# TensorE issue order in `attention` and `project`: next-batch transposes and key/value projections against previous-batch second-layer work

A Trainium2 kernel in raw Bass, reviewed for correctness before it was run.

## The reference

~~~python
import numpy as np
import jax
import jax.numpy as jnp
def _softmax(x, axis=-1):
    return jax.nn.softmax(x, axis=axis)
def _gelu(x):
    return jax.nn.gelu(x, approximate=True)
def _silu(x):
    return jax.nn.silu(x)
def _sigmoid(x):
    return jax.nn.sigmoid(x)
def _layernorm(x, axis=-1, eps=1e-05):
    m = jnp.mean(x, axis=axis, keepdims=True)
    v = jnp.var(x, axis=axis, keepdims=True)
    return (x - m) / jnp.sqrt(v + eps)
def _scatter_add(tgt, idx, src, axis=0):
    return tgt.at[idx].add(src)
def _segment_sum(src, seg, n):
    return jax.ops.segment_sum(src, seg, n)
kernel_name = 'mk_conv_preact_d2_conv_nhwc1024_r4_ba72b6'
def setup_inputs(seed: int=0):
    np.random.seed(seed)
    _w = jnp.asarray
    def _rec_inputs():
        import jax
        import jax.numpy as jnp
        _gk = jax.random.key(seed)
        x = -0.000125 + 0.9999 * jax.random.normal(jax.random.fold_in(_gk, 1), (8, 16, 16, 256), jnp.float32)
        return x
    x = _rec_inputs()
    def _L0_conv_setup():
        import jax, jax.numpy as jnp
        import numpy as np
        HEADS = 16
        def _self_attention(x, w_qkv, w_out, heads):
            b, t, d = x.shape
            dh = d // heads
            qkv = x @ w_qkv
            q, k, v = jnp.split(qkv, 3, axis=-1)
            split = lambda z: z.reshape(b, t, heads, dh).transpose(0, 2, 1, 3)
            q, k, v = (split(q), split(k), split(v))
            dots = jnp.einsum('bhie,bhje->bhij', q, k) * d ** (-0.5)
            out = jnp.einsum('bhij,bhje->bhie', dots, v)
            out = out.transpose(0, 2, 1, 3).reshape(b, t, d)
            return out @ w_out
        key = jax.random.key(seed)
        ks = jax.random.split(key, 5)
        B, H, W, D = (8, 16, 16, 256)
        s = D ** (-0.5)
        return {'x': jax.random.normal(ks[0], (B, H, W, D), jnp.float32), 'w_qkv0': jax.random.normal(ks[1], (D, 3 * D), jnp.float32) * s, 'w_out0': jax.random.normal(ks[2], (D, D), jnp.float32) * s, 'w_qkv1': jax.random.normal(ks[3], (D, 3 * D), jnp.float32) * s, 'w_out1': jax.random.normal(ks[4], (D, D), jnp.float32) * s}
    _L0_conv_all = _L0_conv_setup()
    _L0_conv_in = {k: v for k, v in _L0_conv_all.items() if k in ('w_qkv0', 'w_out0', 'w_qkv1', 'w_out1')}
    del _L0_conv_all
    def _L1_conv_setup():
        import jax, jax.numpy as jnp
        import numpy as np
        B, H, W, D = (8, 16, 16, 256)
        def _dist(n, dtype):
            i = jnp.arange(n)
            return jnp.square(i[:, None] - i[None, :]).astype(dtype)
        key = jax.random.key(seed)
        ks = jax.random.split(key, 10)
        s = 0.02
        return {'x': jax.random.normal(ks[0], (B, H, W, D), dtype=jnp.float32), 'Wq': jax.random.normal(ks[1], (D, D), dtype=jnp.float32) * s, 'bq': jnp.zeros((D,), dtype=jnp.float32), 'Wk': jax.random.normal(ks[2], (D, D), dtype=jnp.float32) * s, 'bk': jnp.zeros((D,), dtype=jnp.float32), 'Wv': jax.random.normal(ks[3], (D, D), dtype=jnp.float32) * s, 'bv': jnp.zeros((D,), dtype=jnp.float32), 'Wo': jax.random.normal(ks[4], (D, D), dtype=jnp.float32) * s, 'bo': jnp.zeros((D,), dtype=jnp.float32), 'sigma': jnp.ones((1,), dtype=jnp.float32)}
    _L1_conv_all = _L1_conv_setup()
    _L1_conv_in = {k: v for k, v in _L1_conv_all.items() if k in ('Wq', 'bq', 'Wk', 'bk', 'Wv', 'bv', 'Wo', 'bo', 'sigma')}
    del _L1_conv_all
    return {'x': x, 'L0_conv_w_qkv0': _L0_conv_in['w_qkv0'], 'L0_conv_w_out0': _L0_conv_in['w_out0'], 'L0_conv_w_qkv1': _L0_conv_in['w_qkv1'], 'L0_conv_w_out1': _L0_conv_in['w_out1'], 'L1_conv_Wq': _L1_conv_in['Wq'], 'L1_conv_bq': _L1_conv_in['bq'], 'L1_conv_Wk': _L1_conv_in['Wk'], 'L1_conv_bk': _L1_conv_in['bk'], 'L1_conv_Wv': _L1_conv_in['Wv'], 'L1_conv_bv': _L1_conv_in['bv'], 'L1_conv_Wo': _L1_conv_in['Wo'], 'L1_conv_bo': _L1_conv_in['bo'], 'L1_conv_sigma': _L1_conv_in['sigma']}
def reference(x, L0_conv_w_qkv0, L0_conv_w_out0, L0_conv_w_qkv1, L0_conv_w_out1, L1_conv_Wq, L1_conv_bq, L1_conv_Wk, L1_conv_bk, L1_conv_Wv, L1_conv_bv, L1_conv_Wo, L1_conv_bo, L1_conv_sigma):
    import jax
    import jax.numpy as jnp
    def _L0_conv_ref(x, w_qkv0, w_out0, w_qkv1, w_out1):
        import jax, jax.numpy as jnp
        import numpy as np
        HEADS = 16
        def _self_attention(x, w_qkv, w_out, heads):
            b, t, d = x.shape
            dh = d // heads
            qkv = x @ w_qkv
            q, k, v = jnp.split(qkv, 3, axis=-1)
            split = lambda z: z.reshape(b, t, heads, dh).transpose(0, 2, 1, 3)
            q, k, v = (split(q), split(k), split(v))
            dots = jnp.einsum('bhie,bhje->bhij', q, k) * d ** (-0.5)
            out = jnp.einsum('bhij,bhje->bhie', dots, v)
            out = out.transpose(0, 2, 1, 3).reshape(b, t, d)
            return out @ w_out
        b, hh, ww, d = x.shape
        xh = x.transpose(0, 2, 1, 3).reshape(b * ww, hh, d)
        oh = _self_attention(xh, w_qkv0, w_out0, HEADS)
        oh = oh.reshape(b, ww, hh, d).transpose(0, 2, 1, 3)
        xw = x.reshape(b * hh, ww, d)
        ow = _self_attention(xw, w_qkv1, w_out1, HEADS)
        ow = ow.reshape(b, hh, ww, d)
        return oh + ow
    def _L1_conv_ref(x, Wq, bq, Wk, bk, Wv, bv, Wo, bo, sigma):
        import jax, jax.numpy as jnp
        import numpy as np
        B, H, W, D = (8, 16, 16, 256)
        def _dist(n, dtype):
            i = jnp.arange(n)
            return jnp.square(i[:, None] - i[None, :]).astype(dtype)
        b, h, w, d = x.shape
        gw = 1.0 / (2.0 * jnp.square(sigma))
        q = jnp.einsum('bhwd,ed->bhwe', x, Wq) + bq
        k = jnp.einsum('bhwd,ed->bhwe', x, Wk) + bk
        v = jnp.einsum('bhwd,ed->bhwe', x, Wv) + bv
        r_qk = jnp.einsum('bhwd,bhkd->bhwk', q, k) - gw[0] * _dist(w, x.dtype)
        r_attn = jax.nn.softmax(r_qk, axis=-1)
        r_out = jnp.einsum('bhwk,bhkd->bhwd', r_attn, v)
        c_qk = jnp.einsum('bhwd,bgwd->bwhg', q, k) - gw[0] * _dist(h, x.dtype)
        c_attn = jax.nn.softmax(c_qk, axis=-1)
        c_out = jnp.einsum('bwhg,bgwd->bhwd', c_attn, v)
        out = r_out + c_out
        return jnp.einsum('bhwd,ed->bhwe', out, Wo) + bo
    def _gn(v, G=32, eps=1e-05):
        B_, H_, W_, C_ = v.shape
        g = v.reshape(B_, H_, W_, G, C_ // G)
        m = jnp.mean(g, axis=(1, 2, 4), keepdims=True)
        s = jnp.var(g, axis=(1, 2, 4), keepdims=True)
        return ((g - m) / jnp.sqrt(s + eps)).reshape(v.shape)
    def _ln_c(v, eps=1e-06):
        m = jnp.mean(v, axis=-1, keepdims=True)
        s = jnp.var(v, axis=-1, keepdims=True)
        return (v - m) / jnp.sqrt(s + eps)
    def _ln_t(v, eps=1e-05):
        m = jnp.mean(v, axis=-1, keepdims=True)
        s = jnp.var(v, axis=-1, keepdims=True)
        return (v - m) / jnp.sqrt(s + eps)
    def _to_tokens(v):
        B_, H_, W_, C_ = v.shape
        return v.reshape(B_, H_ * W_, C_)
    def _from_tokens(t, like):
        return t.reshape(like.shape)
    x = x + _L0_conv_ref(_gn(x), L0_conv_w_qkv0, L0_conv_w_out0, L0_conv_w_qkv1, L0_conv_w_out1)
    x = x + _L1_conv_ref(_gn(x), L1_conv_Wq, L1_conv_bq, L1_conv_Wk, L1_conv_bk, L1_conv_Wv, L1_conv_bv, L1_conv_Wo, L1_conv_bo, L1_conv_sigma)
    return x
_drawn_inputs = setup_inputs
def setup_inputs(seed=0):
    import zlib
    import numpy as np
    out = dict(_drawn_inputs(seed))
    spreads = {'L1_conv_bq': (0.0, 0.448),
     'L1_conv_bk': (0.0, 0.8),
     'L1_conv_bv': (0.0, 0.1),
     'L1_conv_bo': (0.0, 0.1)}
    factors = {}
    for name, (base, spread) in spreads.items():
        noise = np.random.default_rng([zlib.crc32(name.encode()), seed]).standard_normal(out[name].shape)
        drawn = base * np.exp(spread * noise) if base else spread * noise
        out[name] = jnp.asarray(drawn.astype(out[name].dtype))
    for name, factor in factors.items():
        out[name] = (out[name] * factor).astype(out[name].dtype)
    return out
~~~

## The kernel before

This version passed the check below.

Parts that the change does not touch are left out, as marked.

~~~python
import concourse.bass as bass
from concourse import mybir
from contextlib import ExitStack
FP32 = mybir.dt.float32
FP32R = mybir.dt.float32r
INT32 = mybir.dt.int32
ALU = mybir.AluOpType
ACT = mybir.ActivationFunctionType
AX = mybir.AxisListType
BATCHES, SIDE, DIM = 8, 16, 256
TOKENS = SIDE * SIDE
P = 128
TT = TOKENS // P
CC = DIM // P
HEAD = 16
GROUP = 8
EPS = 1e-5
QUAD = 32
QUADS = P // QUAD
ACT_KV = 3
TILES = 2 * TT
PAIR = 32
PAIRS = P // PAIR
FOUR = 2 * PAIR
HALVES = P // FOUR
SEQS = P // SIDE
FAR = 1.0e30
def tile_of(n):
    return 1 - n // TT, n % TT
def build(nc, x, w_qkv0, w_out0, w_qkv1, w_out1, wq, bq, wk, bk, wv, bv, wo, bo, sigma, out):
    with ExitStack() as ctx:
        def sb(name, shape, dt=FP32):
            return ctx.enter_context(nc.sbuf_tensor(name, shape, dt))
        def sem(name):
            return ctx.enter_context(nc.semaphore(name))
# ... lines 36 to 117 left out
        bank = [ctx.enter_context(nc.psum_tensor(f"bank{i}", [P, 512], FP32)) for i in range(8)]
# ... lines 119 to 548 left out
                                         wqkv_hi[:, axis, :, 0:DIM].bitcast(FP32), ALU.mult, ALU.subtract)
                dve.tensor_tensor(wqkv_lo[:, axis, :, DIM:3 * DIM], wqkv_in[:, axis, :, DIM:3 * DIM],
                                  wqkv_hi[:, axis, :, DIM:3 * DIM].bitcast(FP32), ALU.subtract).then_inc(w_split, 1)
            low_qkv(1)
            low_qkv(0)
            dve.wait_ge(w_hi_done, 3)
            dve.tensor_tensor(wout_lo[:, :, :, :].rearrange("p a c n -> p (a c n)"), wout_in[:, :, :, :].rearrange("p a c n -> p (a c n)"),
                              wout_hi[:, :, :, :].rearrange("p a c n -> p (a c n)").bitcast(FP32), ALU.subtract).then_inc(w_split, 1)
            dve.wait_ge(bias_loaded, 5 * 16)
            dve.memset(scratch[:, 0, 0:P], 1.0).then_inc(bias_step, 1)
            dve.wait_ge(bias_step, 1)
            for c in range(CC):
                dve.tensor_scalar(bq_rep[:, c, :], scratch[:, 0, 0:P], bias_in[:, 0, c:c + 1], None, ALU.mult)
                last = dve.tensor_scalar(bv2_rep[:, c, :], scratch[:, 0, 0:P], bias_in[:, 2, c:c + 1], 2.0, ALU.mult, ALU.mult)
            last.then_inc(bias_step, 1)
            const(dve.tensor_tensor(neg_gw[:, :], sig[:, :], sig[:, :], ALU.mult))
            const(dve.tensor_scalar(neg_gw[:, :], neg_gw[:, :], -2.0, None, ALU.mult))
            dve.reciprocal(neg_gw[:, :], neg_gw[:, :])
            for t in range(TT):
                last = dve.tensor_scalar(hcol[:, t:t + 1], pi[:, 1:2], float(t * SIDE // TT), None, ALU.add)
            const(last)
            masks = [(row_mask[:, :], P, 2, pi[:, 2:3], 1, pi[:, 1:2])]
            masks += [(col_mask[:, t, :], TOKENS, 1, hcol[:, t:t + 1], 2, pi[:, 2:3]) for t in range(TT)]
            for mask, width, along, mine, across, same in masks:
                inside, dist = scratch[:, 0, 0:width], scratch[:, 1, 0:width]
                dve.tensor_scalar(dist, ji[:, along, 0:width], mine, None, ALU.subtract)
                const(dve.tensor_scalar(inside, ji[:, across, 0:width], same, None, ALU.is_equal))
                const(dve.tensor_tensor(dist, dist, inside, ALU.mult))
                const(dve.tensor_tensor(dist, dist, dist, ALU.mult))
                dve.tensor_scalar(inside, inside, -1.0, FAR, ALU.add, ALU.mult)
                const(dve.tensor_scalar(dist, dist, neg_gw[:, :], None, ALU.mult))
                const(dve.tensor_tensor(mask, dist, inside, ALU.add))
            take_kv(0, 3)
            dve.wait_ge(wot_ready, 1)
            dve.tensor_copy(wo_t[:, :, :].rearrange("p c n -> p (c n)"), trans_bank[:, :]).then_inc(wot_done, 1)
            for i, (lo, hi, src) in enumerate(((g_lo, g_hi, y_bank), (wvo_lo, wvo_hi, kv_bank[1]))):
                dve.wait_ge(fold_hi_done, i + 1)
                dve.tensor_tensor(lo[:, :, :].rearrange("p c n -> p (c n)"), src[:, :],
                                  hi[:, :, :].rearrange("p c n -> p (c n)").bitcast(FP32), ALU.subtract).then_inc(fold_split, 1)
            dve.wait_ge(fold_ready, 3)
            dve.tensor_copy(r_col[:, :], stat_bank[:, 8:8 + CC])
            dve.tensor_copy(c1[:, :], stat_bank[:, 10:10 + CC]).then_inc(bias_step, 1)
            dve.tensor_copy(s0[:, :], stat_bank[:, 12:13]).then_inc(bias_step, 1)
            dve.tensor_tensor(bias_out[:, :], kv_bank[0][:, 0:DIM], bo_row[:, :], ALU.add).then_inc(bias_step, 1)
            attention(0, False, True)
            project(0, True)
            with dve.Fori(1, BATCHES - 1) as b:
                attention(b, True, True)
                project(b, True)
            attention(BATCHES - 1, True, False)
            project(BATCHES - 1, False)
            low_t(BATCHES - 1)
            take_row_term(BATCHES - 1)
            logits(BATCHES - 1)
            maxima(BATCHES - 1)
            low_values(BATCHES - 1)
            split_attn(BATCHES - 1)
            final_sum(BATCHES - 1)
        @block.tensor
        def _(pe):
            def product(dst, pairs, first=True, final=True):
                passes = [(a, b) for (a_hi, a_lo), (b_hi, b_lo) in pairs
                          for a, b in ((a_hi, b_hi), (a_hi, b_lo), (a_lo, b_hi))]
                for i, (a, b) in enumerate(passes):
                    last = pe.matmul(dst, a, b, start=(first and i == 0), stop=(final and i == len(passes) - 1))
                return last
            def transpose_tokens(src):
                for c in range(CC):
                    for t in range(TT):
                        last = pe.transpose(trans_bank[:, c * TOKENS + t * P:c * TOKENS + (t + 1) * P],
                                            src[:, t, c * P:(c + 1) * P], ident[:, :])
                return last
            def group_mean(k, b):
                pe.wait_ge(stat_in[k], 2 * b + 1)
                pe.matmul(stat_bank[:, 0:CC], group_avg[:, :], mv[k][:, :, 0], start=True, stop=True).then_inc(stat_sum[k], 1)
            def group_variance(k, b):
                pe.wait_ge(stat_in[k], 2 * b + 2)
                pe.matmul(stat_bank[:, CC:2 * CC], group_avg[:, :], shift[k][:, 0, :], start=True, stop=True).then_inc(stat_sum[k], 1)
            def project_kv(b, i):
                axis, t = tile_of(i)
                if i == 0:
                    pe.wait_ge(xn_split[0], b + 1)
                if i == 1:
                    pe.wait_ge(o_done, TILES * b)
                if i == TT:
                    pe.wait_ge(turned, b + 1)
                hi, lo = (xt_hi, xt_lo) if axis == 0 else (xn_hi[0], xn_lo[0])
                product(proj_bank[i][:, :],
                        [((hi[:, c, t * P:(t + 1) * P], lo[:, c, t * P:(t + 1) * P]),
                          (wqkv_hi[:, axis, c, DIM:3 * DIM], wqkv_lo[:, axis, c, DIM:3 * DIM])) for c in range(CC)]
                        ).then_inc(kv_proj, 1)
            def project_q(b, i):
                axis = 1 - i
                hi, lo = (xt_hi, xt_lo) if axis == 0 else (xn_hi[0], xn_lo[0])
                pe.wait_ge(kv_act, ACT_KV * b + 2 + i)
                for m in range(CC):
                    last = product(q_bank[i][:, m * TOKENS:(m + 1) * TOKENS],
                                   [((wqkv_hi[:, axis, c, m * P:(m + 1) * P], wqkv_lo[:, axis, c, m * P:(m + 1) * P]),
                                     (hi[:, c, :], lo[:, c, :])) for c in range(CC)])
                last.then_inc(q_proj, 1)
            def carry():
                pe.sem_inc(pe_waited, 1)
            def key_value(b, n):
                axis, t = tile_of(n)
                if t == 0:
                    pe.wait_ge(kv_act, ACT_KV * b + (ACT_KV if axis == 0 else TT))
                    if axis == 0:
                        pe.wait_ge(kv_dve, b + 1)
                    pe.wait_ge(v_placed[axis], 16 * SEQS * (b + 1))
                if n >= 2:
                    pe.wait_ge(kv_masked, TILES * b + n - 1)
                carry()
                for c in range(CC):
                    for pair in range(PAIRS):
                        channels = slice(c * P + pair * PAIR, c * P + (pair + 1) * PAIR)
                        last = pe.matmul(kv_bank[n % 2][pair * PAIR:(pair + 1) * PAIR, c * TOKENS:(c + 1) * TOKENS],
                                         k_v[:, axis, t, 0, channels], v_wide[:, axis, t, :, channels], start=True, stop=True)
                last.then_inc(kv_ready, 1)
            def queries(b, n):
                axis, t = tile_of(n)
                pe.wait_ge(kv_masked, TILES * b + n + 1)
                if n == 0:
                    pe.wait_ge(q_taken, 2 * (b + 1))
                else:
                    pe.wait_ge(o_done, TILES * b + n)
                carry()
                for r in range(HALVES):
                    rows = slice(FOUR * r, FOUR * (r + 1))
                    for c in range(CC):
                        for quad in range(QUADS):
                            first = t * P + quad * QUAD
                            last = pe.matmul(qkv_bank[r][quad * QUAD:(quad + 1) * QUAD, c * 2 * FOUR:(c + 1) * 2 * FOUR],
                                             q[rows, axis, c, first:first + QUAD],
                                             kv[rows, n % 2, c, 2 * quad:2 * quad + 2, :, :], start=True, stop=True)
                last.then_inc(o_ready, 1)
            def transpose_output(b, axis):
                pe.wait_ge(o_done, TILES * b + TT * (2 - axis))
                pe.wait_ge(kv_masked, TILES * b + 4 - axis)
                for c in range(CC):
                    for t in range(TT):
                        last = pe.transpose(ot_bank[1 - axis][:, c * TOKENS + t * P:c * TOKENS + (t + 1) * P],
                                            o_tok[:, axis, t, c * P:(c + 1) * P], ident[:, :])
                last.then_inc(ot_ready, 1)
            def project_out(b, axis):
                pe.wait_ge(o_lo_done, 2 * b + 2 - axis)
                if axis == 1:
                    pe.wait_ge(logits_done, b)
                for t in range(TT):
                    last = product(y_bank[:, t * DIM:(t + 1) * DIM],
                                   [((o_hi[:, axis, c, t * P:(t + 1) * P], o_lo[:, axis, c, t * P:(t + 1) * P]),
                                     (wout_hi[:, axis, c, :], wout_lo[:, axis, c, :])) for c in range(CC)],
                                   first=(axis == 1 and t == 0), final=(axis == 0 and t == TT - 1))
                if axis == 0:
                    last.then_inc(y_ready, 1)
            def project_t(b):
                pe.wait_ge(xn_split[1], b + 1)
                for m in range(CC):
                    last = product(t_bank[:, m * TOKENS:(m + 1) * TOKENS],
                                   [((g_hi[:, c, m * P:(m + 1) * P], g_lo[:, c, m * P:(m + 1) * P]),
                                     (xn_hi[1][:, c, :], xn_lo[1][:, c, :])) for c in range(CC)])
                last.then_inc(t_ready, 1)
            def project_row(b):
                for t in range(TT):
                    for c in range(CC):
                        last = pe.matmul(stat_bank[:, 2 * CC + t:2 * CC + t + 1], xn[1][:, c, t * P:(t + 1) * P],
                                         r_col[:, c:c + 1], start=(c == 0), stop=(c == CC - 1))
                last.then_inc(row_ready, 1)
            def project_values(b):
                for t in range(TT):
                    last = product(vp_bank[:, t * DIM:(t + 1) * DIM],
                                   [((xn_hi[1][:, c, t * P:(t + 1) * P], xn_lo[1][:, c, t * P:(t + 1) * P]),
                                     (wvo_hi[:, c, :], wvo_lo[:, c, :])) for c in range(CC)])
                last.then_inc(vp_ready, 1)
            def scores(b):
                pe.wait_ge(t_lo_done, b + 1)
                for t in range(TT):
                    last = product(s_bank[:, t * TOKENS:(t + 1) * TOKENS],
                                   [((t_hi[:, c, t * P:(t + 1) * P], t_lo[:, c, t * P:(t + 1) * P]),
                                     (xn_hi[1][:, c, :], xn_lo[1][:, c, :])) for c in range(CC)])
                last.then_inc(s_ready, 1)
            def transpose_weights(b):
                pe.wait_ge(attn_ready, b + 1)
                pe.wait_ge(vp_lo_done, b + 1)
                for j in range(TT):
                    for i in range(TT):
                        last = pe.transpose(at_bank[:, (j * TT + i) * P:(j * TT + i + 1) * P],
                                            attn[:, i, j * P:(j + 1) * P], ident[:, :])
                last.then_inc(at_ready, 1)
            def weighted_values(b):
                pe.wait_ge(at_lo_done, b + 1)
                for i in range(TT):
                    last = product(pv_bank[:, i * DIM:(i + 1) * DIM],
                                   [((at_hi[:, j, i, :], at_lo[:, j, i, :]), (vp_hi[:, j, :], vp_lo[:, j, :])) for j in range(TT)])
                last.then_inc(pv_ready, 1)
            def transpose_x(b):
                pe.wait_ge(x_loaded, 16 * (b + 1))
                transpose_tokens(x_in).then_inc(xt_ready[0], 1)
            def attention(b, has_prev, has_next):
                key_value(b, 0)
                key_value(b, 1)
                if has_prev:
                    project_t(b - 1)
                if has_next:
                    transpose_x(b + 1)
                if has_prev:
                    project_row(b - 1)
                queries(b, 0)
                if has_prev:
                    scores(b - 1)
                    pe.wait_ge(row_done, b)
                if has_next:
                    group_mean(0, b + 1)
                key_value(b, 2)
                queries(b, 1)
                if has_next:
                    group_variance(0, b + 1)
                if has_prev:
                    project_values(b - 1)
                transpose_output(b, 1)
                key_value(b, 3)
                queries(b, 2)
                project_out(b, 1)
                queries(b, 3)
                if has_prev:
                    transpose_weights(b - 1)
                if has_next:
                    project_kv(b + 1, 0)
                transpose_output(b, 0)
                if has_prev:
                    weighted_values(b - 1)
            def project(b, has_next):
                if has_next:
                    project_kv(b + 1, 1)
                project_out(b, 0)
                if has_next:
                    project_kv(b + 1, 2)
                pe.wait_ge(x1_ready, b + 1)
                if has_next:
                    pe.wait_ge(xn_ready[0], b + 2)
                transpose_tokens(x1).then_inc(xt_ready[1], 1)
                if has_next:
                    pe.wait_ge(out_ready, b)
                    project_kv(b + 1, 3)
                group_mean(1, b)
                if has_next:
                    project_q(b + 1, 0)
                group_variance(1, b)
                if has_next:
                    project_q(b + 1, 1)
            pe.wait_ge(consts_ready, 1)
            transpose_x(0)
            group_mean(0, 0)
            group_variance(0, 0)
            pe.wait_ge(w_split, 1)
            project_kv(0, 0)
            project_kv(0, 1)
            pe.wait_ge(w_split, 2)
            project_kv(0, 2)
            project_kv(0, 3)
            project_q(0, 0)
            project_q(0, 1)
            pe.wait_ge(l1_loaded, 4 * 16)
            pe.wait_ge(xn_ready[0], 1)
            for e in range(CC):
                for o in range(CC):
                    last = pe.transpose(trans_bank[:, e * DIM + o * P:e * DIM + (o + 1) * P], wl1[:, 3, o, e * P:(e + 1) * P], ident[:, :])
            last.then_inc(wot_ready, 1)
            for m in range(CC):
                for e in range(CC):
                    last = pe.matmul(y_bank[:, m * DIM:(m + 1) * DIM], wl1[:, 0, e, m * P:(m + 1) * P], wl1[:, 1, e, :],
                                     start=(e == 0), stop=(e == CC - 1))
            last.then_inc(fold_ready, 1)
            pe.wait_ge(wot_done, 1)
            for m in range(CC):
                for e in range(CC):
                    last = pe.matmul(kv_bank[1][:, m * DIM:(m + 1) * DIM], wl1[:, 2, e, m * P:(m + 1) * P], wo_t[:, e, :],
                                     start=(e == 0), stop=(e == CC - 1))
            last.then_inc(fold_ready, 1)
            pe.wait_ge(bias_step, 2)
            for i, (weight, vector) in enumerate(((0, 1), (1, 0))):
                for m in range(CC):
                    for e in range(CC):
                        pe.matmul(stat_bank[:, 8 + 2 * i + m:9 + 2 * i + m], wl1[:, weight, e, m * P:(m + 1) * P],
                                  bias_in[:, vector, e:e + 1], start=(e == 0), stop=(e == CC - 1))
            for e in range(CC):
                pe.matmul(stat_bank[:, 12:13], bq_rep[:, e, :], bias_in[:, 1, e:e + 1], start=(e == 0), stop=(e == CC - 1))
            for e in range(CC):
                last = pe.matmul(kv_bank[0][:, 0:DIM], bv2_rep[:, e, :], wo_t[:, e, :], start=(e == 0), stop=(e == CC - 1))
            last.then_inc(fold_ready, 1)
            pe.wait_ge(w_split, 3)
            pe.wait_ge(fold_split, 2)
            pe.wait_ge(bias_step, 5)
            attention(0, False, True)
            project(0, True)
            with pe.Fori(1, BATCHES - 1) as b:
                attention(b, True, True)
                project(b, True)
            attention(BATCHES - 1, True, False)
            project(BATCHES - 1, False)
            project_t(BATCHES - 1)
            project_row(BATCHES - 1)
            scores(BATCHES - 1)
            project_values(BATCHES - 1)
            transpose_weights(BATCHES - 1)
            weighted_values(BATCHES - 1)
_INS = ['x', 'L0_conv_w_qkv0', 'L0_conv_w_out0', 'L0_conv_w_qkv1', 'L0_conv_w_out1', 'L1_conv_Wq', 'L1_conv_bq',
        'L1_conv_Wk', 'L1_conv_bk', 'L1_conv_Wv', 'L1_conv_bv', 'L1_conv_Wo', 'L1_conv_bo', 'L1_conv_sigma']
_OUTS = [((8, 16, 16, 256), 'float32')]
def kernel(**inputs):
    import numpy as _np
    import concourse.bacc as _bacc
    from concourse import mybir as _mybir
    from concourse.bass_utils import run_bass_kernel_spmd as _run
    nc = _bacc.Bacc("TRN2", target_bir_lowering=False, num_devices=1)
    arrays, args = {}, []
    for name in _INS:
        a = _np.ascontiguousarray(inputs[name])
        arrays[f"in_{name}_dram"] = a
        args.append(nc.dram_tensor(f"in_{name}_dram", a.shape, _mybir.dt.from_np(a.dtype), kind="ExternalInput").ap())
    for i, (shape, dtype) in enumerate(_OUTS):
        dt = _mybir.dt.from_np(_np.dtype(dtype))
        args.append(nc.dram_tensor(f"out_{i}_dram", shape, dt, kind="ExternalOutput").ap())
    build(nc, *args)
    r = _run(nc, [arrays], core_ids=[0])
    return r.results[0]["out_0_dram"]
~~~

## The change

The kernel pipelines three batches on TensorE: the second layer of batch b-1, the first-layer attention of batch b, and the preparation of batch b+1. The change issues the work for b+1 earlier. `transpose_x(b + 1)` goes ahead of `project_t(b - 1)`, `project_kv(b + 1, 0)` ahead of `transpose_weights(b - 1)`, and `project_kv(b + 1, 1)` ahead of `weighted_values(b - 1)`. The next batch's statistics and key/value evacuation can then start sooner, and TensorE has work while softmax and weight splitting finish on other engines.

~~~diff
--- before.py
+++ after.py
@@ -745,12 +745,12 @@
                 transpose_tokens(x_in).then_inc(xt_ready[0], 1)
             def attention(b, has_prev, has_next):
                 key_value(b, 0)
                 key_value(b, 1)
+                if has_next:
+                    transpose_x(b + 1)
                 if has_prev:
                     project_t(b - 1)
-                if has_next:
-                    transpose_x(b + 1)
                 if has_prev:
                     project_row(b - 1)
                 queries(b, 0)
                 if has_prev:
@@ -768,18 +768,18 @@
                 key_value(b, 3)
                 queries(b, 2)
                 project_out(b, 1)
                 queries(b, 3)
+                if has_next:
+                    project_kv(b + 1, 0)
                 if has_prev:
                     transpose_weights(b - 1)
-                if has_next:
-                    project_kv(b + 1, 0)
                 transpose_output(b, 0)
+                if has_next:
+                    project_kv(b + 1, 1)
                 if has_prev:
                     weighted_values(b - 1)
             def project(b, has_next):
-                if has_next:
-                    project_kv(b + 1, 1)
                 project_out(b, 0)
                 if has_next:
                     project_kv(b + 1, 2)
                 pe.wait_ge(x1_ready, b + 1)
~~~

## The check

The check is the build for the chip, then a run in the instruction-level simulator with its race detector on. The run must end, and the outputs must be finite and agree with the reference within bounds. The ways it can end:

A. it passes
B. a data race: two accesses to the same memory (SBUF, PSUM or DRAM) that nothing orders, a PSUM bank conflict among them
C. a semaphore race: a wait that different increments can meet, or an increment or clear that is not ordered with a wait and can change what the wait sees
D. deadlock or hang: instructions wait on each other for ever, whether the build finds the cycle, the simulator stops, or the run times out
E. NaN or inf turns up in an output or on the way
F. wrong values: finite, but they differ from the reference by more than the check allows
G. a read of memory that was never written or still holds another tile's data, or an access out of bounds
H. the build refuses the kernel: no space, an operand or instruction that the hardware rules do not allow, or a check of the builder such as low-precision accumulation
I. the chip stops the program with an error

## The review, before the run

The bank assignments and the ACT and DVE bodies are not all shown, so bank sharing is inferred from the waits. For b=0 and b=7 one side of each swapped pair is absent, so TensorE's order is unchanged. Only b=1..6, the `Fori` body, differs.

**`trans_bank`, first move (least trusted).** TensorE writes this bank twice per batch: `transpose_tokens(x_in)` for layer 0 and `transpose_tokens(x1)` for layer 1. Statistics and then normalisation read it. The code shows that `xn_ready` releases it. `project` has `pe.wait_ge(xn_ready[0], b + 2)` before it transposes `x1`, and setup has `pe.wait_ge(xn_ready[0], 1)` before `wo` is transposed into the same bank.

The opposite direction needs the same protection: normalisation of `xn[1]` for b-1 must finish before `transpose_x(b + 1)`. `transpose_x` waits only for `x_loaded`. In the old order the protection came from `project_t(b - 1)`, whose `pe.wait_ge(xn_split[1], b + 1)` ran immediately before it. The split follows the normalisation, so the bank had been read.

Take b=1 in the new order. After `group_variance(1, 0)` TensorE passes these waits before it writes:
- `project_q(1, 1)`: `kv_act` >= 6.
- `key_value(1, 0)`: `kv_act` >= 5 and `v_placed[1]` >= 256.
- `key_value(1, 1)`: no wait.
- `transpose_x(2)`: `x_loaded` >= 48.

None of these names the layer-1 normalisation of batch 0. `stat_in[1]` >= 2 does not help, because normalisation needs the result of the matmul that follows that wait. `kv_act` counts evacuation of first-layer projection tiles. The sixth comes from `project_kv(1, 2)`, issued before `x1` is even transposed. `v_placed` depends on key/value tiles. `x_loaded` cannot depend on the end of batch b, since `transpose_x(b + 1)` precedes `project_out(b, 0)`, and nothing shown ties it to `xn_ready[1]`.

`xn_split[1]` >= 1 is now waited for only after the write. The write and the normalising read therefore touch the same bytes of one bank with no order. The Trainium skill, "PSUM — Partial Sum Buffer", says a TensorE write and another engine's access to the same bank and quadrant must be ordered by semaphore. The two `key_value` calls may delay the write by microseconds, so values could still come out right, but that is timing and not order. An ACT stream that finishes normalisation before its third key/value copy would close this.

**`project_kv(b + 1, 0)` before `transpose_weights(b - 1)`.** Its bank appears to be shared with `kv_bank[0]` and `ot_bank[0]`. `queries(b, 3)` has waited for `kv_masked` >= 4b+4, and `project_out(b, 1)` for `o_lo_done` >= 2b+1. Both still come first. The open risk is a cycle: `xn_split[0]` >= b+2 must not sit behind `split_attn(b - 1)` in DVE order. `group_variance(0, b + 1)` is issued much earlier, so this is probably safe.

**`project_kv(b + 1, 1)` before `weighted_values(b - 1)`.** Its wait, `o_done` >= 4(b+1), equals the one `transpose_output(b, 0)` has just passed. Its bank appears to be a `qkv_bank`. The previous-batch chain `vp_bank`, `at_bank`, `pv_bank` appears to share another bank, guarded by `vp_lo_done`, `at_lo_done` and `out_ready`. No new conflict found.

**`y_bank` and `stat_bank`.** The `logits_done` wait still precedes `project_out(b, 1)`. `row_done` still precedes `group_mean(0, b + 1)`. Safe.

**Counts.** Every batch still issues four `kv_proj` increments, in tile order, and one each of `xt_ready[0]`, `t_ready`, `at_ready` and `pv_ready`. `carry()` is in none of the moved functions. Safe.

**Shapes, dtypes and numerics.** No operand, accumulation flag or matmul changed. Only issue order differs.

Chances: A 0.13, B 0.73, C 0.01, D 0.07, E 0.01, F 0.03, G 0.01, H 0.01, I 0.00.

Forecast: B

## The result

The version failed with a data race.

~~~text
PsumBankConflict: PSUM bank conflict (core 0): PE WRITE(bank0) and the earlier Activation READ(bank0) both use PSUM bank 0, partitions 0-31, and nothing orders them: the earlier instruction is Activation instruction #44 and engine PE is only synchronized with Activation instructions through #42. Two engines may not access one 2048-byte PSUM bank within the same 32-partition quadrant at the same time, reads included and whether or not their bytes overlap (here partitions 0-127 on Activation and 0-127 on PE): the bank is one single-ported RAM per partition and the hardware does not arbitrate. On trn2 the NEFF runs to completion and NRT reports TRAINIUM_NC_ERROR_TYPE_PSUM_COLLISION (NRT_EXEC_COMPLETED_WITH_ERR, code 1004), a colliding read can return corrupted data and a colliding Activation or DVE write is mostly dropped; measured for every pairing of a PE write, an Activation read or write and a DVE read or write in one block, clean across quadrants and across banks. Order the two with a semaphore wait, or put them on different banks. (neuron-cc's scheduler fences such pairs, in a pass concourse does not run; Tile serializes the accesses to each PSUM bank.)
Prior Instruction I-323 : ACT Activation out=[dt.float32@xn1_set+256:[[512, 128], [1, 256]]] in=[dt.float32@bank0_set+256:[[512, 128], [1, 256]], dt.float32@nbias1_set+1:[[2, 128], [1, 1]], dt.float32@rstd1_set+1:[[2, 128], [1, 1]], 0] func=ActivationFunctionType.Identity  update:S[xn_ready1]++1
Current Instruction I-1291 :  PE Matmult wait:S[x_loaded]>=R[PE_tmp_1288] out=[dt.float32@bank0_set:[[512, 128], [1, 128]]] in=[dt.float32@ident_set:[[128, 128], [1, 128]], dt.float32@x_in_set:[[512, 128], [1, 128]]] start_tensor_calc=True stop_tensor_calc=True is_transpose=True tile_size=(128, 128) tile_position=(0, 0) 
~~~

## The repair

A later version passed the same check. Against the failing version:

~~~diff
--- before.py
+++ after.py
@@ -740,18 +740,20 @@
                     last = product(pv_bank[:, i * DIM:(i + 1) * DIM],
                                    [((at_hi[:, j, i, :], at_lo[:, j, i, :]), (vp_hi[:, j, :], vp_lo[:, j, :])) for j in range(TT)])
                 last.then_inc(pv_ready, 1)
             def transpose_x(b):
                 pe.wait_ge(x_loaded, 16 * (b + 1))
                 transpose_tokens(x_in).then_inc(xt_ready[0], 1)
             def attention(b, has_prev, has_next):
                 key_value(b, 0)
                 key_value(b, 1)
+                if has_prev:
+                    pe.wait_ge(xn_ready[1], b)
                 if has_next:
                     transpose_x(b + 1)
                 if has_prev:
                     project_t(b - 1)
                 if has_prev:
                     project_row(b - 1)
                 queries(b, 0)
                 if has_prev:
                     scores(b - 1)
~~~

## Why

The fault is the first move in `attention`. `transpose_x(b + 1)` now runs ahead of `project_t(b - 1)`, and it carries only one wait: `pe.wait_ge(x_loaded, 16 * (b + 1))`. That wait says the input tile has arrived. It says nothing about whether the destination, `trans_bank`, is free.

The tool text fits this. The PE instruction is a transpose of `x_in` with `ident`, waiting on `x_loaded`, and it writes `bank0_set`. In `transpose_tokens` that destination is `trans_bank`, so `trans_bank` is bank 0. The earlier Activation instruction reads `bank0_set+256` and writes `xn1_set+256`, with `nbias1_set+1` and `rstd1_set+1`. That is the second channel half of the layer-1 normalisation, and it increments `xn_ready1`.

The order of events on TensorE is as follows.
- In `project(b - 1)`, `transpose_tokens(x1)` fills `trans_bank`. Then `group_mean(1, b - 1)` and `group_variance(1, b - 1)` run, and the normalisation depends on them.
- In `attention(b)`, `key_value(b, 0)` and `key_value(b, 1)` run. Their waits concern first-layer tiles.
- `transpose_x(b + 1)` then overwrites `trans_bank`.

For b = 1 the waits TensorE passes after `group_variance(1, 0)` are `kv_act` >= 6, `kv_act` >= 5, `v_placed[1]` >= 256 and `x_loaded` >= 48. None is the semaphore that the reported read increments. The tool says PE is ordered with Activation only through #42, and the read is #44.

In the old order, `project_t(b - 1)` came first, and its `pe.wait_ge(xn_split[1], b + 1)` held TensorE at the value b. By its name the split consumes the normalised tile (its code is left out), so that wait also showed that the bank had been read. It protected `transpose_x` from inside another function.

The repair adds `pe.wait_ge(xn_ready[1], b)` before `transpose_x(b + 1)`. The report shows `xn_ready1` incremented by the very read that conflicts. With one increment per batch, the value b means that batch b-1 has been normalised. This is a real order between reader and writer, so it cures the fault. It is also an earlier release than `xn_split[1]`, so the moved transposes need not wait for the split.

The `if has_prev:` guard is right. Batch 0 has no earlier layer-1 normalisation, and setup has already waited for `xn_ready[0]` and `wot_done` on the same bank. In the last batch the wait only precedes the `xn_split[1]` wait in `project_t`.

The two `project_kv` moves have nothing to do with the failure. The repair leaves them in place, and that version passed.

Some points stay unsettled. The Activation body is left out, so neither #42 nor #43 can be named, and the one-increment-per-batch count is inferred from the report and the passing repair. The trip that raised the report is not counted out, although the register-held wait target fits the loop body.

## On a chip

Yes, if the two accesses overlap in time. The Trainium skill page "PSUM — Partial Sum Buffer" says a TensorE write and a ScalarE read in one bank and quadrant raise a collision error (status 1004) and that the colliding read mostly returns wrong data. By the code, the later transposes of the group also overwrite columns 256 to 511, which the normalisation reads; whether they would meet on a chip depends on timing that no run shows.

## The review in hindsight

The forecast was right, and for the right reason. The deciding step was to ask what released `trans_bank` rather than what fed `transpose_x`: "In the old order the protection came from `project_t(b - 1)`, whose `pe.wait_ge(xn_split[1], b + 1)` ran immediately before it." It then listed every wait TensorE passes, for b=1, between `group_variance(1, 0)` and the moved write, and found that none names the layer-1 normalisation. The tool named exactly that writer and that reader.

The review says the write and read "touch the same bytes of one bank". That holds for `transpose_x` as a whole, but not for the reported pair: the matmul writes columns 0 to 127 and the normalisation reads columns 256 to 511. The c = 1 transposes of the same group do reach those columns, and the bank rule needs no shared bytes anyway.

The risk it left open for `project_kv(b + 1, 0)`, a cycle through `xn_split[0]`, was rated "probably safe". The repaired version keeps that move and passes.

## What to carry to other kernels

When a block of work is moved ahead of another on an in-order engine, list the waits inside the block it passes and ask which of them the moved block was relying on. A wait for input data does not show that the destination PSUM bank has been read by its last consumer, unless the increment it waits for is ordered after that read. Check that each writer of a shared bank is ordered, for the right batch, after every engine that read the bank; where that order comes from a wait inside another block, a later reordering can remove it. Check by bank and quadrant, not by byte range.
